# A change to a kernel

A Trainium2 kernel in raw Bass. Each change is traced through the code before it is run; then its result is given, and at the end why.

## The inputs

From the reference program:

~~~python
kernel_name = 'mk_xattn_seq_d1_seqx_r2_432b35'
~~~

The reference program's inputs, by name, type and shape:

~~~text
x: float32 [16, 256, 512]
ctx_1024: float32 [16, 256, 512]
fside_BxSx2_0: float32 [16, 256, 2]
fside_BxS2x2_0: float32 [16, 256, 2]
mask_BxS2_bf1: bool [16, 256]
L0_xattn_q_norm_g: float32 [512]
L0_xattn_q_norm_b: float32 [512]
L0_xattn_kv_norm_g: float32 [512]
L0_xattn_kv_norm_b: float32 [512]
L0_xattn_in_proj_w: float32 [1536, 512]
L0_xattn_in_proj_b: float32 [1536]
L0_xattn_out_proj_w: float32 [512, 512]
L0_xattn_out_proj_b: float32 [512]
L0_xattn_spatial_scale: float32 [16]
L0_xattn_spatial_offset: float32 [16]
L0_xattn_mlp_norm_g: float32 [512]
L0_xattn_mlp_norm_b: float32 [512]
L0_xattn_mlp_w1: float32 [2048, 512]
L0_xattn_mlp_b1: float32 [2048]
L0_xattn_mlp_w2: float32 [512, 2048]
L0_xattn_mlp_b2: float32 [512]
~~~

## The kernel

This version passes the check below. Parts that the changes do not touch are left out, as marked.

~~~python
import itertools
from contextlib import ExitStack
import concourse.bass as bass
from concourse import mybir
F32 = mybir.dt.float32
F16 = mybir.dt.float16
U8 = mybir.dt.uint8
ALU = mybir.AluOpType
ACT = mybir.ActivationFunctionType
AX = mybir.AxisListType
P = 128
LN_EPS = 1e-05
# ... lines 13 to 23 left out
    def wait_ge(self, sem, value):
        if value > self.reached.get(id(sem), 0):
            self.reached[id(sem)] = value
            self.engine.wait_ge(sem, value)
def due(slot, first, every, count):
    k, rest = divmod(slot - first, every)
    return (k,) if rest == 0 and 0 <= k < count else ()
def build_block(nc, x, ctx, tok_xy, q_xy, mask, w_qkv, w_o, w_1, w_2, cols, b_o, b_2, sp_scale, sp_offset, out, w2_dram):
    B, L, D = x.shape
    T = ctx.shape[1]
    H = sp_scale.shape[1]
    HD = D // H
    FF = w_1.shape[1]
    KT = D // P
    LC, TC = L // P, T // P
    HG, HPG = H // 4, 4
    MT = FF // P
# ... lines 41 to 44 left out
    assert (B, L, T, D, HD, KT, HG, MT) == (16, 256, 256, 512, 32, 4, 4, 16)
    es = ExitStack()
    with es:
# ... lines 48 to 60 left out
        CH, XT_RING, C_STAGES = 4, 3, 3
# ... lines 62 to 92 left out
        bias_1 = sb("bias_1", [P, MT], F32)
# ... lines 94 to 102 left out
        qk_parts = sb("qk_parts", [P, 3, 2, L], F16)
        stack = sb("stack", [P, STACK_RING, HPG, 2, L], F16)
# ... lines 105 to 140 left out
        DMA = 16
        G_Q, B_Q, G_KV, B_KV, B_IN, G_M, B_M, B_1 = 0, 4, 8, 12, 16, 28, 32, 36
        SEC_Q, SEC_K, SEC_V, SEC_O = range(4)
        ITEM, GROUP, BATCH = 1, HPG, H
        W1, W2 = range(2)
        N_CHUNKS = MT // CH
        UP = 31
        DOWN = UP + 6
        N_STEPS = B * MT
# ... lines 150 to 153 left out
        s_qk, s_qkhi, s_qklo, s_stack = sem("s_qk"), sem("s_qkhi"), sem("s_qklo"), sems("s_stack", STACK_RING)
# ... lines 155 to 161 left out
        s_hhi, s_hlo, s_ht = sem("s_hhi"), sem("s_hlo"), sems("s_ht", 2)
        s_m1, s_u, s_gelu, s_hidhi, s_hidlo, s_m2, s_out = [
            sem(n) for n in ("s_m1", "s_u", "s_gelu", "s_hidhi", "s_hidlo", "s_m2", "s_out")]
        s_w2, s_store = sems("s_w2_", W2_RING), sems("s_store", X1_RING)
        s_w, s_wk, s_wq, s_wc = sems("s_w", 2), sems("s_wk", KT), sems("s_wq", KT), [sems(f"s_wc{i}_", KT) for i in range(C_STAGES)]
        s_colsq, s_colsum, s_wsq, s_wsum, s_tot, s_tsb, s_n2, s_pow, s_gs, s_cst = [
            sem(n) for n in ("s_colsq", "s_colsum", "s_wsq", "s_wsum", "s_tot", "s_tsb", "s_n2", "s_pow", "s_gs", "s_cst")]
        s_whi, s_wlo, s_w2st, s_invw, s_wh = sem("s_whi"), sem("s_wlo"), sems("s_w2st", W2_RING), sem("s_invw"), sem("s_wh")
        s_mkept, s_tv, s_brow, s_bcol, s_brow_o, s_bo_all = sem("s_mkept"), sem("s_tv"), sem("s_brow"), sem("s_bcol"), sem("s_brow_o"), sem("s_bo_all")
        s_row, s_rowd, s_rowd_1 = sem("s_row"), sems("s_rowd", 3), sem("s_rowd_1")
        ID_ONES, ID_HALF, ID_FILL, ID_STACK = 1, 3, 4, 5
        AT = {SEC_K: 0, SEC_Q: 1, SEC_V: 2, SEC_O: 3}
        N_W, AT_W1, AT_W2 = 12, 4, 8
        WSQ = (KT, 2 * KT, 2 * KT + 1, 2 * KT + 2)
        BIAS_K, BIAS_Q, BIAS_V, BIAS_1 = 2, 4, 5, 6
        def n_steps(qkv, o, w1, w2):
            return list(itertools.accumulate(list(qkv) + [o] + 4 * [w1] + 4 * [w2]))
        WSUM = n_steps((2, 2, 1), 0, 2, 1)
        N2 = n_steps((3, 3, 3), 1, 3, 1)
# ... lines 181 to 189 stand in the diff
        def n_hi(w, k):
            return KT * w + k + 1
        def n_tile(b, n):
            return 4 * b + n + 1
        def n_half(b, tt):
            return 2 * b + tt + 1
        def n_pair(b, which):
            return 2 * b + which + 1
        def n_qk(G, which):
            return 2 * G + which + 1
        def n_stack(G):
            return 5 * DMA * (G // STACK_RING + 1)
        def n_pt(i):
            return DMA * (i // PT_RING + 1)
        QK_PROJ = -7
        V_PROJ, O_PROJ, H_APPLY = (0, 4), (23, 25), (25, 27)
        vo_uses = []
        for slot in range(FIRST_SLOT, LAST_SLOT):
            for tt in range(2):
# ... lines 209 to 219 left out
        ps_bias = {SEC_K: ps_down[0], SEC_Q: ps_down[1], SEC_V: ps_down[0]}
        ps_bias_1, ps_tot = ps_up[1], ps_up[0]
        def total_columns(w):
            return slice(0 if w == 0 else 13 + 2 * w, 14 + 2 * w if w in (AT[SEC_O],) or w >= AT_W2 else 15 + 2 * w)
        fill = attnT[:, 0, HI, 0:2, :]
        mask_kept = stack[97:97 + B, 0, 0, 0, :]
# ... lines 226 to 246 left out
        def qk_of(which):
            side = 1 - which
            his = slice(1, 3) if which else slice(0, 2)
            return ps_qk[:, which * L:(which + 1) * L], qk_parts[:, his, side, :], qk_parts[:, 0 if which else 2, side, :]
        def qk_bias(G, which):
            sec = SEC_Q if which else SEC_K
            return bias_qkv[:, sec * KT + G % HG:sec * KT + G % HG + 1]
        def w_src(sec):
            src = w_o if sec == SEC_O else w_qkv[:, sec * D:(sec + 1) * D]
            return src.rearrange("(k p) n -> p k n", p=P)
        def c_src(n, k):
            if n < N_CHUNKS:
                return w_1[k * P:(k + 1) * P, n * D:(n + 1) * D]
            m = KT * (n - N_CHUNKS) + k
            return w_2[m * P:(m + 1) * P, :]
        def staged(n, k):
            return c_stage[n % C_STAGES][:, k, :]
        def n_staged(n):
            return DMA * (n // C_STAGES + 1)
        def w2_stage(s):
            return w_2_sb[:, s % W2_RING, :, :].bitcast(F32).rearrange("p w n -> p (w n)")
        def sync_program(engine):
            e, gate = engine, Gate(engine)
            def load_tile(b, n):
                gate.wait_ge(s_xlo, n_tile(b - 1, n))
                e.dma_start(raw[:, n, :], (c_rows if n < 2 else x_rows)[b * 2 + n % 2]).then_inc(s_raw[n], DMA)
# ... lines 273 to 285 stand in the diff
                src = mask_kept[b:b + 1, :].rearrange("p (o t) -> p o t", o=1).to_broadcast([1, HPG, T])
                e.dma_start(stack[96:97, ring, :, 1, :], src).then_inc(s_stack[ring], DMA)
            def p_turn(i):
                gate.wait_ge(s_plo, i + 1)
                if i >= PT_RING:
                    gate.wait_ge(s_pv, (i - PT_RING) // 4 + 1)
                src = p_nat[:, i % NAT_RING, :, :, :].rearrange("p w c t -> p (w c t)")
                e.dma_start_transpose(pT[:, i % PT_RING, :, :], src).then_inc(s_pt[i % PT_RING], DMA)
            def bias_turn(sec):
                gate.wait_ge(s_row, AT[sec] + 1)
                e.dma_start(bias_qkv[:, sec * KT:(sec + 1) * KT], (row_q if sec == SEC_Q else row_kv)[:]).then_inc(s_rowd[sec], DMA)
            def bias_turn_1():
                gate.wait_ge(s_row, ROW_1)
                for c in range(N_CHUNKS):
                    e.dma_start(bias_1[:, c * CH:(c + 1) * CH], rows_1[32 * c:32 * c + 1, :]).then_inc(s_rowd_1, DMA)
            def keep_mask():
                gate.wait_ge(s_mrow, 2)
                e.dma_start(mask_kept, mask_row[:]).then_inc(s_mkept, DMA)
            def x_turn(b, n):
                gate.wait_ge(s_xlo, n_tile(b, n))
                if n < 2:
                    gate.wait_ge(s_qk, n_qk(4 * (b - 2) + 3, 1))
                else:
                    gate.wait_ge(s_qk, n_qk(4 * (b - 1) + 3, 0))
                    gate.wait_ge(s_v, n_half(b - 1, 1))
                e.dma_start_transpose(xT_of(b, n // 2)[:, n % 2, :, :], x_nat[:, n % 2, :, :].rearrange("p w d -> p (w d)")).then_inc(s_xt[n], DMA)
            def h_turn(b, tt):
                gate.wait_ge(s_hlo, n_half(b, tt))
                gate.wait_ge(s_m1, MT * (b - 1))
                gate.wait_ge(s_wlo, n_piece(2 * N_CHUNKS - 3, KT - 1))
                e.dma_start_transpose(hT[:, b % 2, tt, :, :], h_nat[:, tt, :, :].rearrange("p w d -> p (w d)")).then_inc(s_ht[tt], DMA)
            def load_residual(t):
# ... lines 318 to 320 left out
                if t >= KT:
                    gate.wait_ge(s_rowd_1, N_CHUNKS * DMA)
                gate.wait_ge(s_store[ring], DMA * (t // X1_RING))
                e.dma_start(x1[:, ring, :], x_rows[t]).then_inc(s_res[ring], DMA)
            def load_w2(s):
                ring = s % W2_RING
                gate.wait_ge(s_w2st[ring], DMA * ((MT - 1 - ring) // W2_RING + 1))
                gate.wait_ge(s_m2, s - W2_RING + 1)
                e.dma_start(w2_stage(s), w2_dram[s % MT]).then_inc(s_w2[ring], DMA)
# ... lines 330 to 332 left out
            def load_weight(sec):
                e.dma_start(w_stage[sec][:], w_src(sec)).then_inc(s_w[sec - SEC_V], DMA)
            def load_quarters(sec):
                for k in range(KT):
                    e.dma_start(w_stage[sec][:, k, :], w_src(sec)[:, k, :]).then_inc((s_wk if sec == SEC_K else s_wq)[k], DMA)
            def load_chunk(n, k):
                if n >= C_STAGES:
                    gate.wait_ge(s_wlo, n_piece(n - C_STAGES, k))
                    gate.wait_ge(s_brow, 3 + min(n - C_STAGES + 1, N_CHUNKS))
                e.dma_start(staged(n, k), c_src(n, k)).then_inc(s_wc[n % C_STAGES][k], DMA)
            def store_w2(s):
                gate.wait_ge(s_wlo, n_piece(N_CHUNKS, s))
                e.dma_start(w2_dram[s], w2_stage(s)).then_inc(s_w2st[s % W2_RING], DMA)
            def load_small():
                e.dma_start(scale_neg[:], sp_scale.to_broadcast([P, H])).then_inc(s_small, DMA)
                e.dma_start(offset_sb[:], sp_offset.to_broadcast([P, H])).then_inc(s_small, DMA)
                e.dma_start(q_neg[:], q_xy).then_inc(s_small, DMA)
            def load_mask():
                e.dma_start(mask_u8[:], mask).then_inc(s_mask, DMA)
            def load_out_bias():
                e.dma_start(b_o_sb[:], b_o.to_broadcast([P, D])).then_inc(s_bo, DMA)
            def load_mlp_bias():
                e.dma_start(b_2_sb[:], b_2.to_broadcast([P, D])).then_inc(s_b2, DMA)
            for slot in range(FIRST_SLOT, LAST_SLOT + 1):
                if slot == -32:
                    e.dma_start(cols_sb[:], cols).then_inc(s_cols, DMA)
# ... lines 359 to 365 stand in the diff
                    load_small()
                    load_mask()
                    load_coordinates(0)
                if slot == 0:
                    load_out_bias()
                if slot == 6:
                    load_mlp_bias()
                for sec, at_slot in ((SEC_K, -26), (SEC_Q, -19), (SEC_V, 2)):
                    if slot == at_slot:
# ... lines 375 to 384 stand in the diff
                    x_turn(b, n)
                for tt in range(LC):
                    for b in due(slot, H_APPLY[tt] + 2, BATCH, B):
                        h_turn(b, tt)
                for s in due(slot, 20, ITEM, MT):
                    store_w2(s)
                for s in due(slot, DOWN - 2, ITEM, N_STEPS):
                    load_w2(s)
                for b, n in at_tile(slot, (-33, -32, -21, -20), (-32, -32, -30, -30), (-2, -1, 2, 3), (6, 7, 11, 12)):
                    load_tile(b, n)
                for b in after_first(slot, -4, 1):
                    load_coordinates(b)
                for tt in range(LC):
                    for b in due(slot, 18 + tt, BATCH, B):
# ... lines 399 to 406 stand in the diff
        def tensor_program(engine):
            e, gate = engine, Gate(engine)
            def weight_bias(sec):
                gate.wait_ge(s_cols, DMA)
                b_ln = B_Q if sec == SEC_Q else B_KV
                if sec == SEC_V:
                    gate.wait_ge(s_row, ROW_K)
                for k in range(KT):
                    if sec == SEC_V:
                        gate.wait_ge(s_w[0], DMA)
                    else:
                        gate.wait_ge((s_wk if sec == SEC_K else s_wq)[k], DMA)
                    mm = e.matmul(ps_bias[sec][0:1, :], cols_sb[:, b_ln + k:b_ln + k + 1], w_stage[sec][:, k, :],
                                  start=(k == 0), stop=(k == KT - 1))
                mm.then_inc(s_brow)
            def w1_bias(c, k):
                gate.wait_ge(s_wc[c % C_STAGES][k], n_staged(c))
                mm = e.matmul(ps_bias_1[32 * c:32 * c + 1, :], cols_sb[:, B_M + k:B_M + k + 1], staged(c, k),
                              start=(k == 0), stop=(k == KT - 1))
                if k == KT - 1:
                    mm.then_inc(s_brow)
            def value_bias_out():
                gate.wait_ge(s_bcol, BIAS_V)
                gate.wait_ge(s_w[1], DMA)
                for k in range(KT):
                    mm = e.matmul(ps_down[0][:], bias_v[:, k, :], w_stage[SEC_O][:, k, :], start=(k == 0), stop=(k == KT - 1))
# ... lines 433 to 441 left out
            def qk_project():
                for G in range(N_HG):
                    b, hg = divmod(G, HG)
                    for which, sec in ((0, SEC_K), (1, SEC_Q)):
                        for tt in range(LC):
                            gate.wait_ge(s_xt[2 * which + tt], DMA * (b + 1))
                        gate.wait_ge(s_qklo, n_qk(G, which) - 1)
                        gate.wait_ge(s_wlo, AT[sec] + 1)
# ... lines 450 to 457 left out
            def vo_project():
                for use in vo_uses:
                    kind, b, tt = use
                    if kind == "v":
                        gate.wait_ge(s_xt[tt], DMA * (b + 1))
                        gate.wait_ge(s_wlo, AT[SEC_V] + 1)
                    else:
                        gate.wait_ge(s_alo, 4 * b + 4)
                        gate.wait_ge(s_wlo, AT[SEC_O] + 1)
                    gate.wait_ge(*vo_empty(use))
                    for k in range(KT):
                        for xp, wp in PASSES:
                            first, last = (k, xp, wp) == (0, 0, 0), (k, xp, wp) == (KT - 1,) + PASSES[-1]
                            if kind == "v":
                                mm = e.matmul(ps_vo[:], xT_of(b, 0)[:, tt, xp * KT + k, :],
                                              w_sec[SEC_V][:, wp, k, :], start=first, stop=last)
                            else:
                                mm = e.matmul(ps_vo[:], attnT[:, b % 2, xp, k, tt * P:(tt + 1) * P],
                                              w_sec[SEC_O][:, wp, k, :], start=first, stop=last)
# ... lines 477 to 479 left out
            def scores(i):
                ring, j = (i // 4) % STACK_RING, i % 4
                gate.wait_ge(s_stack[ring], n_stack(i // 4))
                gate.wait_ge(s_max, 2 * (i - 1) + 2)
                for lc in range(LC):
                    mm = e.matmul(ps_s[:, lc * T:(lc + 1) * T], stack[0:97, ring, j, 0, lc * P:(lc + 1) * P],
                                  stack[0:97, ring, j, 1, :], start=True, stop=True)
                mm.then_inc(s_score)
            def attend(G):
                b, hg = divmod(G, HG)
                for i in range(4 * G, 4 * G + HPG):
# ... lines 491 to 494 left out
                for n, (tc, pp, vp) in enumerate(rounds):
                    for j in range(HPG):
                        h = hg * HPG + j
# ... lines 498 to 501 left out
            def mlp_up(s):
                b, m = divmod(s, MT)
                for tt in range(LC):
                    gate.wait_ge(s_ht[tt], DMA * (b + 1))
                gate.wait_ge(s_wlo, n_piece(N_CHUNKS - 1, KT - 1))
# ... lines 507 to 514 left out
            def mlp_down(s):
                b, m = divmod(s, MT)
                chunk, i = divmod(s, CH)
# ... lines 518 to 520 left out
                gate.wait_ge(s_wh, 2 * N_CHUNKS * KT)
                for tt in range(LC):
                    if m == 0:
                        gate.wait_ge(s_out, 2 * (b - 1) + tt + 1)
                    for hp, wp in PASSES:
                        mm = e.matmul(ps_down[tt][:], hid[:, chunk % HID_RING, i, hp, tt * P:(tt + 1) * P], w_2_sb[:, s % W2_RING, wp, :],
                                      start=(m == 0 and (hp, wp) == PASSES[0]), stop=(m == MT - 1 and (hp, wp) == PASSES[-1]))
                mm.then_inc(s_m2)
            def clear_rows():
                e.matmul(ps_bias_1[:], w_sec[SEC_K][:, HI, 0, 0:P], w_sec[SEC_K][:, HI, 0, :], start=True, stop=True)
# ... lines 531 to 534 left out
            def keep_busy(bank, count):
                if bank is ps_down[0]:
                    gate.wait_ge(s_bo_all, 1)
                gate.wait_ge(s_wlo, AT[SEC_K] + 1)
                for _ in range(count):
                    e.matmul(bank[:], w_sec[SEC_K][:, HI, 0, 0:P], w_sec[SEC_K][:, HI, 0, :], start=True, stop=True)
# ... lines 541 to 544 left out
            for slot in range(FIRST_SLOT, LAST_SLOT + 1):
                for at_slot, count in ((-32, 10), (-30, 1), (-26, 1), (-8, 14), (-6, 6), (-2, 8)):
                    if slot == at_slot:
# ... lines 548 to 550 left out
                for sec, at_slot in ((SEC_K, -31), (SEC_Q, -29), (SEC_V, 0)):
                    if slot == at_slot:
# ... lines 553 to 557 left out
                for s in due(slot, UP, ITEM, N_STEPS):
# ... lines 559 to 563 left out
                for w in range(N_W):
                    if slot == TOTAL[w]:
                        total(w)
                for step in due(slot, 1, ITEM, MT):
                    w1_bias(*divmod(step, CH))
                for tt in range(2):
                    vo_ready += STEPS * len(due(slot, V_PROJ[tt], BATCH, B))
                    vo_ready += STEPS * len(due(slot, O_PROJ[tt], BATCH, B))
                vo_done = min(VO_FILL, vo_ready)
                for _ in range(vo_done):
                    next(vo)
                vo_ready -= vo_done
                for G in due(slot, 9, GROUP, N_HG):
                    attend(G)
                for i in due(slot, UP, ITEM, N_ITEMS - 1 - UP):
                    scores(UP + 1 + i)
                if 0 <= slot < DOWN:
                    taken = 1 + (3 if due(slot, 9, GROUP, N_HG) else 0) + (6 if slot % 2 else 0) + (6 if slot >= UP else 0)
                    taken += vo_done + (4 if due(slot, 1, ITEM, MT) else 0)
                    taken += 16 if slot in (0, 5) else 0
                    keep_busy(ps_pv if slot < 9 else ps_down[0], max(0, SLOT_STEPS - taken))
                for s in due(slot, DOWN, ITEM, N_STEPS):
# ... lines 586 to 591 stand in the diff
            def quarter_squares(sec, quarters):
                for k in quarters:
                    gate.wait_ge((s_wk if sec == SEC_K else s_wq)[k], DMA)
                    gate.wait_ge(s_wsq, KT * AT[sec] - KT + k + 1)
                    e.activation(square_out[:, k * D:(k + 1) * D], w_stage[sec][:, k, :], ACT.Square,
                                 accum_out=w_ssq[:, AT[sec], k:k + 1]).then_inc(s_wsq)
            def weight_square(sec):
                w = AT[sec]
                gate.wait_ge(s_w[sec - SEC_V], DMA)
                gate.wait_ge(s_wsq, WSQ[w - 1])
                e.activation(square_out[:], w_stage[sec][:].rearrange("p k n -> p (k n)"), ACT.Square,
                             accum_out=sums[:, 13 + 2 * w:14 + 2 * w]).then_inc(s_wsq)
            def chunk_square(n, k):
                gate.wait_ge(s_wc[n % C_STAGES][k], n_staged(n))
                gate.wait_ge(s_row, ROW_Q)
                gate.wait_ge(s_wh, KT * n + k)
                e.activation(ps_down[1][:], staged(n, k), ACT.Square, accum_out=ssq[:, KT * n + k:KT * n + k + 1]).then_inc(s_wh)
            def by_column(row):
                return row.rearrange("p (q m) -> p m q", m=KT)
            def bias_row(sec):
                gate.wait_ge(s_brow, AT[sec] + 1)
                if sec == SEC_V:
                    gate.wait_ge(s_rowd[SEC_K], DMA)
                e.activation(by_column((row_q if sec == SEC_Q else row_kv)[:]), ps_bias[sec][0:1, :].rearrange("p (m q) -> p m q", m=KT), ACT.Copy).then_inc(s_row)
            def bias_rows_1():
                gate.wait_ge(s_brow, 3 + N_CHUNKS)
# ... lines 618 to 620 left out
            def weight_hi(sec, pieces):
                gate.wait_ge(s_gs, GAINED_Q if sec == SEC_Q else GS[AT[sec]])
                for k in pieces:
                    scale = factor[:, 2:3] if sec == SEC_O else gain[:, sec, k:k + 1]
                    e.activation(w_sec[sec][:, HI, k, :], w_stage[sec][:, k, :], ACT.Copy, scale=scale).then_inc(s_whi)
            def w1_hi(c, k):
                gate.wait_ge(s_gs, GS[AT_W1 + c])
# ... lines 628 to 630 left out
            def w2_hi(s):
                c, m = divmod(s, CH)
                gate.wait_ge(s_gs, GS[AT_W2 + c])
                gate.wait_ge(s_w2st[s % W2_RING], DMA * (s // W2_RING))
                e.activation(w_2_sb[:, s % W2_RING, HI, :], staged(N_CHUNKS + c, m), ACT.Copy, scale=w_2_scale[:, c:c + 1]).then_inc(s_whi)
# ... lines 636 to 639 left out
            def qk_hi(G, which):
                gate.wait_ge(s_qk, n_qk(G, which))
                if G:
                    gate.wait_ge(s_stack[(G - 1) % STACK_RING], n_stack(G - 1))
                gate.wait_ge(s_bcol, BIAS_Q if which else BIAS_K)
                src, hi, _ = qk_of(which)
                twice = src.rearrange("p (o l) -> p o l", o=1).to_broadcast([P, 2, L])
# ... lines 647 to 654 left out
            def attn_hi(G):
                b, hg = divmod(G, HG)
# ... lines 657 to 659 left out
            def dist_square(b, c):
# ... lines 661 to 665 left out
                gate.wait_ge(s_rowd[SEC_Q], DMA)
# ... lines 667 to 674 left out
            def up_out(s):
                chunk, i = divmod(s, CH)
                gate.wait_ge(s_m1, s + 1)
                gate.wait_ge(s_hidlo, chunk - U_RING + 1)
                gate.wait_ge(s_gs, GS[AT_W1 + 3])
                gate.wait_ge(s_bcol, BIAS_1)
                gate.wait_ge(s_wlo, n_piece(2 * N_CHUNKS - 2, KT - 1))
                e.activation(u[:, chunk % U_RING, i, :], ps_up[s % 2][:, 0:L], ACT.Identity, scale=up_scale[:, chunk % N_CHUNKS:chunk % N_CHUNKS + 1],
                             bias=bias_1[:, s % MT:s % MT + 1]).then_inc(s_u)
# ... lines 684 to 687 left out
            for slot in range(FIRST_SLOT, LAST_SLOT + 1):
# ... lines 689 to 692 left out
                        qk_hi(G, which)
                for G in due(slot, 10, GROUP, N_HG):
                    if slot >= UP:
                        attn_hi(G)
                for i in due(slot, 0, ITEM, N_ITEMS):
                    exps(i)
                for G in due(slot, 10, GROUP, N_HG):
                    if slot < UP:
                        attn_hi(G)
                for s in due(slot, UP, ITEM, N_STEPS):
                    up_out(s)
                for tt in range(TC):
                    for b in due(slot, V_PROJ[tt] + 2, BATCH, B):
                        v_hi(b, tt)
                for sec, at_slot in ((SEC_K, -29), (SEC_Q, -24), (SEC_V, 1)):
                    if slot == at_slot:
                        bias_row(sec)
                if slot == 17:
                    bias_rows_1()
# ... lines 712 to 735 stand in the diff
                for chunk in due(slot, UP + CH - 1, CH, B * N_CHUNKS):
                    mlp_gelu(chunk)
                for b in after_first(slot, 2, 10):
                    dist_sqrt(b)
        def vector_program(engine):
            e, gate = engine, Gate(engine)
            def column_sums():
                gate.wait_ge(s_colsq, 1)
                e.tensor_reduce(sums[:, 0:13], cols_sq[:].rearrange("p (s k) -> p s k", k=KT), AX.X, ALU.add).then_inc(s_colsum)
            def weight_sums(w):
                gate.wait_ge(s_colsum, 1)
                square, gained = sums[:, 13 + 2 * w:14 + 2 * w], sums[:, 14 + 2 * w:15 + 2 * w]
                if w < AT_W1:
                    gate.wait_ge(s_wsq, WSQ[w])
                    if w != AT[SEC_V]:
                        e.tensor_reduce(square, w_ssq[:, w, :], AX.X, ALU.add).then_inc(s_wsum)
                        gate.wait_ge(s_wsum, WSUM[w] - 1)
                    g = 0 if w == AT[SEC_Q] else 2
                    e.tensor_tensor(gained, square, sums[:, g:g + 1], ALU.mult).then_inc(s_wsum)
                    return
                n = w - AT_W1
                gate.wait_ge(s_wh, KT * n + KT)
                e.tensor_reduce(square, ssq[:, KT * n:KT * n + KT], AX.X, ALU.add).then_inc(s_wsum)
                if w < AT_W2:
                    gate.wait_ge(s_wsum, WSUM[w] - 1)
                    e.tensor_tensor(gained, square, sums[:, 7:8], ALU.mult).then_inc(s_wsum)
            def square_norm(w):
# ... lines 763 to 767 left out
                if w == AT[SEC_O] or w >= AT_W2:
                    e.tensor_scalar(mine, square, TINY, None, ALU.max).then_inc(s_n2)
                    return
                shift, bias = {AT[SEC_K]: (3, 4 + SEC_K), AT[SEC_Q]: (1, 4 + SEC_Q), AT[SEC_V]: (3, 4 + SEC_V)}.get(w, (8, 9 + w - AT_W1))
# ... lines 772 to 777 left out
            def gains(w):
# ... lines 779 to 782 left out
                if w < AT[SEC_O]:
                    sec = {AT[s]: s for s in (SEC_K, SEC_Q, SEC_V)}[w]
                    g = G_Q if sec == SEC_Q else G_KV
                    e.tensor_scalar(gain[:, sec, :], cols_sb[:, g:g + KT], my_inv, W_SCALE, ALU.mult, ALU.mult).then_inc(s_gs)
                    if sec != SEC_V:
                        e.tensor_scalar(b_scale[:, sec:sec + 1], my_inv, A_SCALE, None, ALU.mult).then_inc(s_gs)
                elif w == AT[SEC_O]:
                    e.tensor_scalar(factor[:, 2:3], my_inv, W_SCALE_WIDE, None, ALU.mult).then_inc(s_gs)
                    e.scalar_tensor_tensor(out=factor[:, 3:4], in0=mine, scalar=1.0 / (A_SCALE * W_SCALE_WIDE),
                                           in1=norm[:, AT[SEC_V]:AT[SEC_V] + 1], op0=ALU.mult, op1=ALU.mult).then_inc(s_gs)
                elif w < AT_W2:
                    c = w - AT_W1
                    e.tensor_scalar(gain_1[:, c, :], cols_sb[:, G_M:G_M + KT], my_inv, W_SCALE_WIDE, ALU.mult, ALU.mult).then_inc(s_gs)
                    e.tensor_scalar(up_scale[:, c:c + 1], mine, 1.0 / (H_SCALE * W_SCALE_WIDE), None, ALU.mult).then_inc(s_gs)
                else:
                    c = w - AT_W2
                    e.tensor_scalar(w_2_scale[:, c:c + 1], my_inv, W_SCALE_WIDE, None, ALU.mult).then_inc(s_gs)
                    e.tensor_tensor(hid_norm[:, 0, c:c + 1], mine, norm[:, AT_W1 + c:AT_W1 + c + 1], ALU.mult).then_inc(s_gs)
            def score_factors():
                key, query = slice(AT[SEC_K], AT[SEC_K] + 1), slice(AT[SEC_Q], AT[SEC_Q] + 1)
                e.scalar_tensor_tensor(out=factor[:, 0:1], in0=norm[:, query], scalar=-SCORE_SCALE / A_SCALE ** 2,
                                       in1=norm[:, key], op0=ALU.mult, op1=ALU.mult).then_inc(s_gs)
                e.scalar_tensor_tensor(out=factor[:, 1:2], in0=inv[:, query], scalar=A_SCALE ** 2 / SCORE_SCALE,
                                       in1=inv[:, key], op0=ALU.mult, op1=ALU.mult).then_inc(s_gs)
            def hidden_norm():
                gate.wait_ge(s_gs, GS[N_W - 1])
                e.tensor_tensor(hid_norm[:, 1, :], hid_norm[:, 0, :], hid_norm[:, 0, :], ALU.mult).then_inc(s_n2)
                gate.wait_ge(s_n2, N2[-1] + 1)
                e.tensor_reduce(norm2[:, N_W:N_W + 1], hid_norm[:, 1, :], AX.X, ALU.add).then_inc(s_n2)
                gate.wait_ge(s_n2, N2[-1] + 2)
                e.tensor_scalar(norm2[:, N_W:N_W + 1], norm2[:, N_W:N_W + 1], TINY, None, ALU.max).then_inc(s_n2)
            def hidden_scales():
                gate.wait_ge(s_pow, N_W + 1)
                e.reciprocal(inv[:, N_W:N_W + 1], norm[:, N_W:N_W + 1]).then_inc(s_invw)
                gate.wait_ge(s_invw, N_W + 1)
                e.tensor_scalar(hid_scale[:], norm[:, AT_W2:N_W], inv[:, N_W:N_W + 1], A_SCALE, ALU.mult, ALU.mult).then_inc(s_gs)
                e.tensor_scalar(factor[:, 4:5], norm[:, N_W:N_W + 1], 1.0 / (A_SCALE * W_SCALE_WIDE), None, ALU.mult).then_inc(s_gs)
            def small_negate():
                gate.wait_ge(s_small, 3 * DMA)
                e.tensor_scalar(q_neg[:], q_neg[:], -1.0, None, ALU.mult).then_inc(s_cst)
            def small_scale():
                gate.wait_ge(s_gs, GS[AT[SEC_Q]])
                e.tensor_scalar(scale_neg[:], scale_neg[:], factor[:, 1:2], -1.0, ALU.mult, ALU.mult).then_inc(s_cst)
                e.tensor_scalar(offset_sb[:], offset_sb[:], factor[:, 1:2], None, ALU.mult).then_inc(s_cst)
            def bias_column(sec):
                part = slice(sec * KT, (sec + 1) * KT)
# ... lines 829 to 835 stand in the diff
                gate.wait_ge(s_wsq, WSQ[3])
                part = slice(SEC_V * KT, (SEC_V + 1) * KT)
                e.tensor_tensor(bias_qkv[:, part], bias_qkv[:, part], cols_sb[:, B_IN + SEC_V * KT:B_IN + (SEC_V + 1) * KT],
                                ALU.add).then_inc(s_tv)
                gate.wait_ge(s_tv, 1)
                e.tensor_copy(bias_v[:], bias_qkv[:, part].rearrange("p (k o) -> p k o", o=1).to_broadcast([P, KT, P])).then_inc(s_bcol)
            def bias_out():
                gate.wait_ge(s_brow_o, 1)
                gate.wait_ge(s_bo, DMA)
                e.tensor_tensor(b_o_sb[:], ps_down[0][:], b_o_sb[:], ALU.add).then_inc(s_bo_all)
            def bias1_columns():
                gate.wait_ge(s_rowd_1, N_CHUNKS * DMA)
                e.tensor_tensor(bias_1[:], bias_1[:], cols_sb[:, B_1:B_1 + MT], ALU.add).then_inc(s_bcol)
            def weight_lo(sec, pieces):
                for k in pieces:
                    gate.wait_ge(s_whi, n_hi(AT[sec], k))
                    scale = factor[:, 2:3] if sec == SEC_O else gain[:, sec, k:k + 1]
                    sub = e.scalar_tensor_tensor(out=w_sec[sec][:, LO, k, :], in0=w_stage[sec][:, k, :], scalar=scale,
                                                 in1=w_sec[sec][:, HI, k, :], op0=ALU.mult, op1=ALU.subtract)
                    if k == KT - 1:
                        sub.then_inc(s_wlo)
            def w1_lo(c, k):
                gate.wait_ge(s_whi, n_hi(AT_W1 + c, k))
# ... lines 859 to 863 left out
            def w2_lo(s):
                c, m = divmod(s, CH)
                gate.wait_ge(s_whi, n_hi(AT_W2, s))
                e.scalar_tensor_tensor(out=w_2_sb[:, s % W2_RING, LO, :], in0=staged(N_CHUNKS + c, m), scalar=w_2_scale[:, c:c + 1],
                                       in1=w_2_sb[:, s % W2_RING, HI, :], op0=ALU.mult, op1=ALU.subtract).then_inc(s_wlo)
            def masks():
                gate.wait_ge(s_mask, DMA)
                e.tensor_scalar(mask_f32[:], mask_u8[:], 0.0, -3.0e38, ALU.is_equal, ALU.mult).then_inc(s_mrow)
                gate.wait_ge(s_mrow, 1)
                e.tensor_scalar(mask_row[:], mask_f32[:], 3.0e38, None, ALU.mult).then_inc(s_mrow)
# ... lines 874 to 895 left out
            def qk_lo(G, which):
                gate.wait_ge(s_qkhi, n_qk(G, which))
                src, hi, lo = qk_of(which)
                e.scalar_tensor_tensor(out=lo, in0=src, scalar=qk_bias(G, which), in1=hi[:, 0, :], op0=ALU.add, op1=ALU.subtract).then_inc(s_qklo)
            def score_max(i):
# ... lines 901 to 904 left out
                gate.wait_ge(s_gs, GS[AT[SEC_Q]])
# ... lines 906 to 923 left out
            def attn_lo(G):
                b, hg = divmod(G, HG)
# ... lines 926 to 928 left out
            def add_residual(b, tt):
# ... lines 930 to 933 left out
                gate.wait_ge(s_gs, GS[AT[SEC_O]])
# ... lines 935 to 946 left out
            def hid_lo(chunk):
                gate.wait_ge(s_hidhi, chunk + 1)
                e.scalar_tensor_tensor(out=hid[:, chunk % HID_RING, :, LO, :], in0=u[:, chunk % U_RING, :, :], scalar=hid_scale[:, chunk % N_CHUNKS:chunk % N_CHUNKS + 1],
                                       in1=hid[:, chunk % HID_RING, :, HI, :], op0=ALU.mult, op1=ALU.subtract).then_inc(s_hidlo)
            def mlp_out(t):
                tile = x1[:, t % X1_RING, :]
                gate.wait_ge(s_m2, MT * (t // 2 + 1))
                gate.wait_ge(s_xb2, t + 1)
                e.scalar_tensor_tensor(out=tile, in0=ps_down[t % 2][:], scalar=factor[:, 4:5], in1=tile, op0=ALU.mult, op1=ALU.add).then_inc(s_out)
            for slot in range(FIRST_SLOT, LAST_SLOT + 1):
                if slot == -31:
                    column_sums()
                for i in due(slot, 0, ITEM, N_ITEMS):
                    score_max(i)
                for k in due(slot, 2, 2, N_ITEMS // 2):
                    inverse(k)
                for b, n in at_tile(slot, (-30, -29, -17, -17), (-30, -30, -28, -27), (1, 2, 4, 4), (9, 10, 15, 15)):
                    norm_stats(b, n)
                    norm_aggregate(b, n)
# ... lines 966 to 973 stand in the diff
                    if slot == NORM[w]:
                        square_norm(w)
                    if slot == GAIN[w]:
                        gains(w)
                if slot == 31:
# ... lines 979 to 994 stand in the diff
                    bias_out()
                if slot == 21:
                    bias1_columns()
                for tt in range(LC):
                    for b in due(slot, O_PROJ[tt] + 2, BATCH, B):
                        add_residual(b, tt)
                        h_stats(b, tt)
                    for b in due(slot, DOWN + MT, BATCH, B):
                        mlp_out(2 * b + tt)
                for i in due(slot, 3, ITEM, N_ITEMS):
                    p_lo(i)
                for which in range(2):
                    for G in due(slot, QK_PROJ + 2 * which + 1, GROUP, N_HG):
                        qk_lo(G, which)
                for G in due(slot, 10, GROUP, N_HG):
                    if slot >= UP:
# ... lines 1011 to 1021 stand in the diff
                for tt in range(LC):
                    for b in due(slot, H_APPLY[tt] + 1, BATCH, B):
# ... lines 1024 to 1030 stand in the diff
                for G in due(slot, 10, GROUP, N_HG):
                    if slot < UP:
                        attn_lo(G)
        def gpsimd_program(engine):
            e, gate = engine, Gate(engine)
            def norm_root(w):
                gate.wait_ge(s_n2, N2[w] if w < N_W else N2[-1] + 3)
                gate.wait_ge(s_id, ID_HALF)
                e.tensor_tensor(norm[:, w:w + 1], norm2[:, w:w + 1], half[:, 0, 0:1], ALU.pow).then_inc(s_pow)
            def norm_rstd(b, which):
                gate.wait_ge(s_ve, n_pair(b, which))
                gate.wait_ge(s_id, ID_HALF)
                gate.wait_ge(s_ap, n_tile(b - 1, 2 * which + 1))
                e.tensor_tensor(rstd[:, pair(which)], var_eps[:, pair(which)], half[:, 1, 0:2], ALU.pow).then_inc(s_rs)
            def h_rstd(b, tt):
                t = 2 * b + tt
                gate.wait_ge(s_hve, t + 1)
                gate.wait_ge(s_hap, t - 1)
                e.tensor_tensor(rstd[:, 4 + tt:5 + tt], var_eps[:, 4 + tt:5 + tt], half[:, 1, 0:1], ALU.pow).then_inc(s_hrs)
            def norm_apply(b, n):
# ... lines 1051 to 1085 left out
            def bias_tile(i):
                b, h = divmod(i, H)
# ... lines 1088 to 1092 left out
            def hid_hi(chunk):
                gate.wait_ge(s_gelu, chunk + 1)
                gate.wait_ge(s_m2, CH * (chunk - HID_RING + 1))
                gate.wait_ge(s_gs, GS_ALL)
                gate.wait_ge(s_wlo, n_piece(2 * N_CHUNKS - 1, KT - 1))
                e.tensor_scalar(hid[:, chunk % HID_RING, :, HI, :], u[:, chunk % U_RING, :, :], hid_scale[:, chunk % N_CHUNKS:chunk % N_CHUNKS + 1], 1.0,
# ... lines 1099 to 1115 left out
            e.memset(stack[96:97, :, :, 0, :], 1.0).then_inc(s_id)
            gate.wait_ge(s_id, ID_STACK)
            for slot in range(FIRST_SLOT, LAST_SLOT + 1):
                for w in range(AT_W1):
                    if slot == NORM[w]:
# ... lines 1121 to 1132 left out
                for i in due(slot, -2, ITEM, N_ITEMS):
                    bias_tile(i)
                for i in due(slot, 2, ITEM, N_ITEMS):
                    p_hi(i)
                for w in range(AT_W1, N_W):
                    if slot == NORM[w]:
# ... lines 1139 to 1143 left out
                for chunk in due(slot, UP + CH, CH, B * N_CHUNKS):
# ... lines 1145 to 1159 left out
def kernel(**inputs):
# ... lines 1161 to 1165 left out
    B, L, D = x.shape
# ... lines 1167 to 1194 left out
~~~

## The check

Each version is built for the chip and then run in the instruction-level simulator with its race detector on. The run must end, and the outputs must be finite and agree with the reference within bounds. A version can fail by a data race, a semaphore race, a deadlock, NaN or inf, wrong values, a read of memory that it has not written, or a refusal by the build. The simulator fills memory that was never written with NaN and refuses most reads of bytes that still belong to an earlier tile.

## Change 1, to the kernel above

~~~diff
--- before.py
+++ after.py
@@ -181,9 +181,9 @@
         GS = n_steps((2, 4, 1), 2, 2, 2)
         GS_ALL = GS[-1] + 2
         GAINED_Q = GS[0] + 2
-        TOTAL = (-30, -26, -3, 0) + tuple(range(0, 32, 4))
-        NORM = (-28, -24, -2, 0) + tuple(range(1, 33, 4))
-        GAIN = (-26, -22, -1, 1) + tuple(range(2, 34, 4))
+        TOTAL = (-30, -26, -3, 1) + tuple(range(1, 17, 4)) + tuple(range(16, 32, 4))
+        NORM = (-28, -24, -2, 1) + tuple(range(2, 18, 4)) + tuple(range(17, 33, 4))
+        GAIN = (-26, -22, -1, 2) + tuple(range(3, 19, 4)) + tuple(range(18, 34, 4))
         ROW_K, ROW_Q, ROW_V, ROW_1 = 1, 2, 3, 4
         def n_piece(n, k):
             return 4 + KT * n + k + 1
@@ -273,13 +273,13 @@
             def load_coordinates(b):
                 gate.wait_ge(s_sq, 4 * b)
                 e.dma_start(tok_rows[:], tok_xy[b:b + 1].to_broadcast([P, 2, T])).then_inc(s_xy, DMA)
-            def stack_copies(G):
+            def stack_copies(G, heads=range(HPG)):
                 b, ring = G // HG, G % STACK_RING
                 gate.wait_ge(s_qklo, n_qk(G, 1))
                 gate.wait_ge(s_score, 4 * (G - STACK_RING) + 4)
                 gate.wait_ge(s_mkept, DMA)
                 gate.wait_ge(s_id, ID_STACK)
-                for j in range(HPG):
+                for j in heads:
                     src = qk_parts[32 * j:32 * j + 32, :, :, :].rearrange("p r w l -> p r (w l)")
                     dst = stack[0:96, ring, j, :, :].rearrange("p w l -> p (w l)")
                     e.dma_start(dst, src).then_inc(s_stack[ring], DMA)
@@ -359,7 +359,7 @@
                 for sec, at_slot in ((SEC_K, -31), (SEC_Q, -29)):
                     if slot == at_slot:
                         load_quarters(sec)
-                for sec, at_slot in ((SEC_V, -25), (SEC_O, -14)):
+                for sec, at_slot in ((SEC_V, -25), (SEC_O, -2)):
                     if slot == at_slot:
                         load_weight(sec)
                 if slot == -28:
@@ -375,10 +375,10 @@
                         bias_turn(sec)
                 if slot == 18:
                     bias_turn_1()
-                if slot == -18:
+                if slot == -4:
                     keep_mask()
                 for G in due(slot, QK_PROJ + 4, GROUP, N_HG):
-                    stack_copies(G)
+                    stack_copies(G, range(HPG // 2) if G == 0 else range(HPG))
                 for i in due(slot, 4, ITEM, N_ITEMS):
                     p_turn(i)
                 for b, n in at_tile(slot, (-18, -17, -9, -8), (-27, -26, -20, -19), (5, 6, 8, 9), (14, 15, 23, 24)):
@@ -399,8 +399,10 @@
                         load_residual(2 * b + tt)
                     for b in due(slot, DOWN + MT + 2 + tt, BATCH, B):
                         store_out(2 * b + tt)
-                for step in due(slot, -6, ITEM, 2 * N_CHUNKS * KT):
+                for step in due(slot, -5, ITEM, MT):
                     load_chunk(*divmod(step, KT))
+                for step in due(slot, MT - 6, ITEM, MT):
+                    load_chunk(*divmod(MT + step, KT))
             for ring in range(X1_RING):
                 last = (N_TILES - 1 - ring) // X1_RING
                 e.wait_ge(s_store[ring], DMA * (last + 1))
@@ -586,6 +588,11 @@
                     mlp_down(s)
         def scalar_program(engine):
             e, gate = engine, Gate(engine)
+            def stack_copies_first():
+                gate.wait_ge(s_qklo, n_qk(0, 1))
+                for j in range(HPG // 2, HPG):
+                    src = qk_parts[32 * j:32 * j + 32, :, :, :].rearrange("p r w l -> p r (w l)")
+                    e.dma_start(stack[0:96, 0, j, :, :].rearrange("p w l -> p (w l)"), src).then_inc(s_stack[0], DMA)
             def columns_square():
                 gate.wait_ge(s_cols, DMA)
                 e.activation(cols_sq[:], cols_sb[:], ACT.Square).then_inc(s_colsq)
@@ -712,24 +719,28 @@
                 for sec, at_slot in ((SEC_K, -26), (SEC_Q, -20), (SEC_V, -1)):
                     if slot == at_slot:
                         weight_hi(sec, range(KT))
-                for half_of in due(slot, 1, ITEM, 2):
+                for half_of in due(slot, 2, ITEM, 2):
                     weight_hi(SEC_O, range(2 * half_of, 2 * half_of + 2))
                 for sec, quarters, at_slot in ((SEC_K, range(KT), -31), (SEC_Q, range(2), -30), (SEC_Q, range(2, KT), -29)):
                     if slot == at_slot:
                         quarter_squares(sec, quarters)
-                for sec, at_slot in ((SEC_V, -4), (SEC_O, 0)):
+                for sec, at_slot in ((SEC_V, -3), (SEC_O, 0)):
                     if slot == at_slot:
                         weight_square(sec)
+                if slot == -4:
+                    stack_copies_first()
                 for c in range(2):
                     if slot == -5:
                         dist_square(0, c)
                     for b in after_first(slot, -1 + c, 7 + c):
                         dist_square(b, c)
-                if slot == -4:
+                if slot == -3:
                     dist_sqrt(0)
-                for step in due(slot, -4, ITEM, 2 * N_CHUNKS * KT):
+                for step in due(slot, -3, ITEM, MT):
                     chunk_square(*divmod(step, KT))
-                for step in due(slot, 2, ITEM, MT):
+                for step in due(slot, MT - 4, ITEM, MT):
+                    chunk_square(*divmod(MT + step, KT))
+                for step in due(slot, 3, ITEM, MT):
                     w1_hi(*divmod(step, KT))
                 for s in due(slot, 18, ITEM, MT):
                     w2_hi(s)
@@ -829,7 +840,7 @@
                 gate.wait_ge(s_rowd[sec], DMA)
                 e.tensor_tensor(bias_qkv[:, part], bias_qkv[:, part], cols_sb[:, B_IN + sec * KT:B_IN + (sec + 1) * KT], ALU.add).then_inc(s_bcol)
                 gate.wait_ge(s_bcol, 2 * AT[sec] + 1)
-                gate.wait_ge(s_gs, GS[AT[sec]])
+                gate.wait_ge(s_gs, GAINED_Q if sec == SEC_Q else GS[AT[sec]])
                 e.tensor_scalar(bias_qkv[:, part], bias_qkv[:, part], b_scale[:, sec:sec + 1], None, ALU.mult).then_inc(s_bcol)
             def bias_v_spread():
                 gate.wait_ge(s_rowd[SEC_V], DMA)
@@ -966,8 +977,10 @@
                 for w, at_slot in ((AT[SEC_K], -29), (AT[SEC_Q], -25), (AT[SEC_V], -3)):
                     if slot == at_slot:
                         weight_sums(w)
-                for n in due(slot, 0, KT, 2 * N_CHUNKS):
-                    weight_sums(AT_W1 + n)
+                for c in due(slot, 1, KT, N_CHUNKS):
+                    weight_sums(AT_W1 + c)
+                for c in due(slot, MT, KT, N_CHUNKS):
+                    weight_sums(AT_W2 + c)
                 for b, which in at_pair(slot, (-29, -17), (-30, -27), (2, 4), (10, 15)):
                     norm_eps(b, which)
                 for w in range(N_W):
@@ -979,16 +992,15 @@
                     hidden_norm()
                 if slot == 33:
                     hidden_scales()
-                if slot == -22:
+                if slot == -26:
                     small_negate()
                 if slot == -21:
                     bias_column(SEC_K)
-                if slot == -20:
+                if slot == -5:
+                    masks()
+                    bias_column(SEC_Q)
                     score_factors()
-                    masks()
                     small_scale()
-                if slot == -5:
-                    bias_column(SEC_Q)
                 if slot == 4:
                     bias_v_spread()
                 if slot == 6:
@@ -1011,11 +1023,11 @@
                         attn_lo(G)
                 for chunk in due(slot, UP + CH + 1, CH, B * N_CHUNKS):
                     hid_lo(chunk)
-                for sec, pieces, at_slot in ((SEC_K, range(2), -23), (SEC_K, range(2, KT), -22), (SEC_Q, range(KT), -21),
+                for sec, pieces, at_slot in ((SEC_K, range(1), -23), (SEC_K, range(1, KT), -22), (SEC_Q, range(KT), -21),
                                             (SEC_V, range(KT), 0)):
                     if slot == at_slot:
                         weight_lo(sec, pieces)
-                for half_of in due(slot, 1, ITEM, 2):
+                for half_of in due(slot, 2, ITEM, 2):
                     weight_lo(SEC_O, range(2 * half_of, 2 * half_of + 2))
                 for b, n in at_tile(slot, (-19, -18, -10, -9), (-30, -27, -24, -22), (4, 5, 7, 8), (13, 14, 22, 23)):
                     x_lo(b, n)
@@ -1024,7 +1036,7 @@
                         h_lo(b, tt)
                     for b in due(slot, V_PROJ[tt] + 2, BATCH, B):
                         v_lo(b, tt)
-                for step in due(slot, 3, ITEM, MT):
+                for step in due(slot, 4, ITEM, MT):
                     w1_lo(*divmod(step, KT))
                 for s in due(slot, 19, ITEM, MT):
                     w2_lo(s)
~~~

### Trace

1. Hunks in order.
 - TOTAL/NORM/GAIN: w=3 and the W1 group move one slot later; W2 keeps 16/17/18 onward.
 - stack_copies gains `heads`; for G=0 it copies j=0,1 (stack ring 0, s_stack[0]).
 - The w_o load (s_w[1]) moves from -14 to -2.
 - keep_mask moves from -18 to -4.
 - load_chunk is split: steps 0..15 at -5..10, steps 16..31 at 10..25.
 - scalar gets stack_copies_first: DMAs for j=2,3 at slot -4.
 - scalar: weight_hi(O) at 2,3; V square at -3; dist_sqrt(0) at -3; chunk_square at -3..12 and 12..27; w1_hi from 3.
 - bias_column(Q) waits GAINED_Q.
 - vector: weight_sums at 1,5,9,13 and 16,20,24,28.
 - vector: small_negate at -26; masks, bias_column(Q), score_factors, small_scale at -5.
 - vector: weight_lo(K) split 1+3; weight_lo(O) at 2,3; w1_lo from 4.

2. Does the count on s_gs still mean the same values? GS = 2,6,7,9,11,13,15,17,19,21,23,25 and GAINED_Q = 4. Vector order: gains(K) at -26 gives 2, gains(Q) at -22 gives 4, score_factors at -5 gives 6, gains(V) at -1 gives 7, gains(O) at 2 gives 9, W1 c=0 at 3 gives 11. bias_column(Q) now stands before score_factors; with the old wait for 6 it would block its own queue. The new wait for 4 covers `b_scale[:, sec:sec + 1]`, the fourth increment. Then small_scale waits 6, after score_factors. weight_hi(Q) at -20 waits only 4, so it does not need the moved factors. Closed.

3. s_bcol: K gives 1,2 at -21; Q gives 3,4 at -5; qk_hi(0,1) needs BIAS_Q=4. Vector slot -5 waits on s_mask (loaded early), s_mrow 1, s_rowd[Q], s_bcol 3 and s_gs, none of which is raised by a later scalar slot. No cycle.

4. Are stack counts right for G=0? n_stack(0) = 5*16 = 80. Sync issues j=0, j=1 and the mask copy, 48; scalar issues j=2, j=3, 32; total 80. Both `scores` and qk_hi(1,·) wait for 80, so no partial set of the five DMAs meets the wait. The next increments on s_stack[0] are for G=STACK_RING, gated by `gate.wait_ge(s_score, 4 * (G - STACK_RING) + 4)`, which follows the scores that waited for 80. The semaphore is shared by two queues, but the Trainium skill's DMA page warns about waits met by an intermediate count of two DMAs in flight; here only the full sum is waited for.

5. Does the scalar DMA lack a wait that its sync twin has? It waits `s_qklo, n_qk(0, 1)` = 2. qk_lo(0,1) waits s_qkhi 2, so both hi and lo parts have completed. The omitted s_mkept guards stack[97:113]; the omitted s_id guards row 96; its own writes are rows 0:96 of j=2,3, disjoint from both. For G=0 there is no earlier score reader. Later overwriting of qk_parts by qk_hi(1,0) waits s_stack[0] >= 80, and qk_lo(1,0) waits s_qkhi. The DMA page makes the full increment the landing guarantee. A plain copy issued from ACT is a legal HWDGE DMA. Memory side closes.

6. Can the scalar block for ever at -4? qk_lo(0,1) is at vector slot QK_PROJ+3 = -4 and needs qk_hi(0,1). The qk_hi call stands early in the scalar slot body; its slot expression is left out. A later slot there would hang, but vector's use at -4 fits qk_hi at -4, ahead of the new call. Vector slots -5 and -4 wait on nothing that scalar issues after its copies: weight_sums(V) is at -3. No cycle on the printed lines.

7. masks and keep_mask: masks at vector -5 raises s_mrow to 2; sync -4 waits 2; stack_copies(0) at sync -3 waits s_mkept. Could anything consume mask_kept sooner? Only the mask copy inside stack_copies. Where mask_f32 and mask_row lie is left out, so lifetime sharing cannot be settled there.

8. w_o load at -2: readers weight_square(O) at 0 and value_bias_out both wait s_w[1]; the hi pieces come at 2 behind GS 9, which follows the square. Sync before -2 waits on qk_lo(0,1) and s_mkept only from this change, both early enough. Complete.

9. Chunk ring. Step 12 (n=3) loads at slot 7 and waits s_wlo 4+0+1=5, raised by w1_lo step 0 at slot 4, and s_brow 4 from w1_bias step 3 at slot 4. Step 16 (n=4) at 10 waits w1_lo step 4 at slot 8 and s_brow 5 at slot 8. Step 31 at 25 waits w2_lo(3) at 22. At slot 10 step 15 precedes step 16. chunk_square step 0 at -3 follows its load at -5; at slot 12 step 15 precedes step 16; step 31 at 27. The chunk_square read of a slot is finished before reuse because w*_lo follows whi, which follows s_gs, which follows weight_sums on s_wh. All trips hold.

10. Norm chain. weight_sums(4) at 1 waits s_wh 4, raised by scalar slots -3..0. total(3) and total(4) both fall in tensor slot 1, square_norm(3) in vector slot 1, square_norm(4) in 2: the earlier spacing (0,0 / 0,1) shifted by one, so the left-out guards on ps_tot meet the same order. Vector slot 1 never waits on total(4). gpsimd norm_root(3) at 1 and norm_root(4) at 2 keep s_pow in order; gains(3) precedes square_norm(4) in slot 2. Middle: W1 c=3 has 13/14/15, W2 c=0 has sums 16 on s_wh 20 (scalar slots to 15), gains 18. Last: sums at 28 on s_wh 32 (scalar to 27), gains 30, hidden_norm 31.

11. Split order. s_whi: O at 2,3, then w1_hi(0,0) later in slot 3, w1_hi step 15 at 18 ahead of w2_hi(0). s_wlo: O's single increment at slot 3 gives 4, w1_lo step 0 at 4 gives 5, matching n_piece(0,0). w1_hi step 4c sits at 3+4c, equal to GAIN. Vector reaches gains(4) in slot 3 before weight_lo(O), so scalar is not stuck. weight_lo(K) still increments only at k=3.

12. V square at -3: s_wsq reaches 9, vector weight_sums(V) at -3 waits 9, total at -3, norm -2, gain -1, weight_hi(V) at -1. square_out is also written at slot 0 for O, so the one-slot delay enters no lifetime that O does not already reach later. small_negate at -26 waits s_small 48, from loads at -28. dist_sqrt(0) at -3 precedes bias_tile(0) at -2.

13. No fault follows from the printed lines. The riskiest new access is the scalar-queue copy of qk_parts into stack ring 0, closed by `gate.wait_ge(s_qklo, n_qk(0, 1))` and the full count of 80 at the readers. The left-out placement of mask_row and the qk_hi slot leave some doubt. The forecast is that the version passes.

Verdict before the run: it passes the check (chance of passing: 82 in 100).

### Result

The version passed the check.

## Why change 1 passed

A near version deadlocked:

~~~text
DeadlockException: Deadlock detected!
simulate(): machine quiescent with 43 timeline(s) still parked — deadlock:
  core 0 I-12130: parked on SemWait { wait: SyncWait { sync_type: semaphore, id: 123, ant_name: Some("s_qklo"), wait_mode: sem_ge_imm, wait_value: Some(2), wait_reg: None }, receive_overhead_ns: 29 }
  core 0 I-164: parked on SemWait { wait: SyncWait { sync_type: semaphore, id: 123, ant_name: Some("s_qklo"), wait_mode: sem_ge_imm, wait_value: Some(2), wait_reg: None }, receive_overhead_ns: 0 }
[cut]
~~~

From that version to this one:

~~~diff
--- before.py
+++ after.py
@@ -841,5 +841,5 @@
                 e.tensor_tensor(bias_qkv[:, part], bias_qkv[:, part], cols_sb[:, B_IN + sec * KT:B_IN + (sec + 1) * KT], ALU.add).then_inc(s_bcol)
                 gate.wait_ge(s_bcol, 2 * AT[sec] + 1)
-                gate.wait_ge(s_gs, GS[AT[sec]])
+                gate.wait_ge(s_gs, GAINED_Q if sec == SEC_Q else GS[AT[sec]])
                 e.tensor_scalar(bias_qkv[:, part], bias_qkv[:, part], b_scale[:, sec:sec + 1], None, ALU.mult).then_inc(s_bcol)
             def bias_v_spread():
~~~

The easiest place to break is the vector queue at slot -5, where `bias_column(SEC_Q)` now stands before `score_factors()`.

`GS` accumulates to 2, 6, 7, and so on, and `GAINED_Q` is 4. Before `score_factors`, `s_gs` holds 2 from `gains` of K plus 2 from `gains` of Q. The last two of the six come only from `score_factors`. The new wait for 4 covers `b_scale[:, sec:sec + 1]`, whose write is the fourth increment. `small_scale` still waits for 6, but it runs after `score_factors`.

The near version kept `gate.wait_ge(s_gs, GS[AT[sec]])`, a wait for 6, in `bias_column`. The vector queue then stops before the instructions that would raise 5 and 6. `s_bcol` stays at 3, while `qk_hi(0, 1)` needs `BIAS_Q` = 4. `qk_lo(0, 1)`, at vector slot -4, is never reached, so `s_qklo` stays at 1. That fits the two printed parks on `s_qklo` at 2. They are downstream waiters; the vector's own park is likely among the cut lines.

In the kernel before the change, `score_factors` stood at slot -20 and `bias_column(SEC_Q)` at -5, so waiting for 6 was safe.

The deciding rule comes from the code: a queue cannot pass a wait whose increments stand later on that same queue.

The trace in hindsight. The forecast was right, and step 2 decided it: it recounted `s_gs` and said the old wait for 6 "would block its own queue", which is the near version's deadlock.

Step 8 is false in "waits on qk_lo(0,1) and s_mkept only". `keep_mask` at sync slot -4 waits `s_mrow` for 2 on the same queue, as step 7 itself records; this does not alter the finding.

Steps 6, 7, 10 and 12 leaned partly on left-out lines: the `qk_hi` slot, the place of `mask_row`, the guards on `ps_tot`, and the lifetime of `square_out`. The pass settles these for the simulated run only; a chip run is not run.

To carry over. When a call is moved ahead of another on one engine's queue, recount each semaphore value it waits for from the increments already issued before its new place, and check that this lower count still covers the operand it reads.
